# A change to a kernel

A Trainium2 kernel in raw Bass. Each change is traced through the code before it is run; then its result is given, and at the end why.

## The inputs

From the reference program:

~~~python
kernel_name = 'mk_macaron_d1_jaxref_r4_5dcc6d'
~~~

The reference program's inputs, by name, type and shape:

~~~text
L0_attn_x: float32 [2, 2048, 256]
L0_attn_Wq: float32 [256, 256]
L0_attn_bq: float32 [256]
L0_attn_Wk: float32 [256, 256]
L0_attn_bk: float32 [256]
L0_attn_Wv: float32 [256, 256]
L0_attn_bv: float32 [256]
L0_attn_Wo: float32 [256, 256]
L0_attn_bo: float32 [256]
L0_ffn_router_w: float32 [4, 256]
L0_ffn_rn_g: float32 [256]
L0_ffn_rn_b: float32 [256]
L0_ffn_w1: float32 [4, 256, 512]
L0_ffn_ln_g: float32 [4, 512]
L0_ffn_ln_b: float32 [4, 512]
L0_ffn_w2: float32 [4, 512, 256]
L0_ffn_on_g: float32 [256]
L0_ffn_on_b: float32 [256]
~~~

## The kernel

This version passes the check below. Parts that the changes do not touch are left out, as marked.

~~~python
from contextlib import ExitStack
import concourse.bass as bass
from concourse import mybir
ALU = mybir.AluOpType
ACT = mybir.ActivationFunctionType
AX = mybir.AxisListType
F32 = mybir.dt.float32
F16 = mybir.dt.float16
U32 = mybir.dt.uint32
I32 = mybir.dt.int32
RMAX = bass.bass_isa.ReduceOp.max
P = 128
# ... lines 13 to 20 left out
def macaron_kernel(nc, x, Wq, bq, Wk, bk, Wv, bv, Wo, bo, router_w, rn_g, rn_b, w1, ln_g, ln_b, w2, on_g, on_b, out):
    NB, T, D = x.shape
    E, _, H = w1.shape
    NT = NB * T // P
    KC = D // P
# ... lines 26 to 35 left out
    NJ = 2 * GT + E - 1
    R_HS, R_HT, R_Y, R_C = 4, 4, 3, 2
    x_t = x.rearrange("b (n p) d -> p (b n) d", p=P)
    out_t = out.rearrange("b (n p) d -> p (b n) d", p=P)
    slots_in = [nc.dram_tensor(f"slots_in{b}", (NJ * P, 2 * D), F16).ap() for b in range(2)]
    slots_out = [nc.dram_tensor(f"slots_out{b}", (NJ * P, D), F32).ap() for b in range(2)]
    with ExitStack() as ctx:
        def sb(name, shape, dt=F32):
            return ctx.enter_context(nc.sbuf_tensor(name, shape, dt))
        def sem(name):
            return ctx.enter_context(nc.semaphore(name))
        bank = [ctx.enter_context(nc.psum_tensor(f"bank{i}", [P, 512], F32)) for i in range(8)]
        X = sb("X", [P, NT, D])
        w1h = sb("w1h", [P, E, KC, H], F16)
        w1l = sb("w1l", [P, E, KC, H], F16)
        w2h = sb("w2h", [P, E, HC, D], F16)
        w2l = sb("w2l", [P, E, HC, D], F16)
        gramh = sb("gramh", [P, KC, E, D], F16)
        graml = sb("graml", [P, KC, E, D], F16)
        routw = sb("routw", [P, KC, 2 * E], F16)
# ... lines 56 to 59 left out
        ident16 = sb("ident16", [P, P], F16)
        upper16 = sb("upper16", [P, P], F16)
        ones16 = sb("ones16", [P, P], F16)
# ... lines 63 to 65 left out
        before = sb("before", [P, E, E])
        after = sb("after", [P, E, E])
        jrow = sb("jrow", [P, NJ])
        area = sb("area", [P, 101 * 256])
# ... lines 70 to 89 left out
        hrow = at_kb(58, [GT, 2, D], F16)
        hTa = at_kb(74, [2, 2 * KC, P], F16)
        hs = at_kb(76, [R_HS, 2, D], F16)
        hT = at_kb(80, [R_HT, 2 * KC, P], F16)
        h2 = at_kb(84, [2, D])
        Rh = at_kb(86, [2, HC, P], F16)
        Rl = at_kb(88, [2, HC, P], F16)
        ysb = at_kb(90, [R_Y, D])
        yA = at_kb(93, [R_C, D])
        yB = at_kb(95, [R_C, D])
        acc = at_kb(97, [R_C, D])
        junk = at_kb(99, [D], F16)
        wqkv = at_kb(0, [4, KC, D])
        sm = at_kb(0, [NG, 4, P])
        shl = at_kb(8, [2, 2, NG, 4, P], F16)
        ktok = at_kb(24, [2, 2, TB, D], F16)
        vtok = at_kb(32, [2, 2, TB, D], F16)
        qx = at_kb(40, [HPC, KC, 2, BT], F16)
# ... lines 108 to 110 left out
        qp = at_kb(84, [KC, 2, BT], F16)
        kp = at_kb(88, [2, KC, 2, BT], F16)
# ... lines 113 to 140 left out
        wTh = sb("wTh", [P, 3, KC, D], F16)
        wTl = sb("wTl", [P, 3, KC, D], F16)
# ... lines 143 to 155 left out
        h = sb("h", [P, TB, D])
        lga = sb("lga", [P, GT, E])
        lgc = sb("lgc", [P, GT, E])
        lgd = sb("lgd", [P, GT, E])
        lmax = sb("lmax", [P, GT])
        ex = sb("ex", [P, GT, E])
        choice = sb("choice", [P, 1024])
        gt, ge, picks = choice[:, 0:256], choice[:, 256:512], choice[:, 512:768]
        gt, ge = (a.rearrange("p (t e f) -> p t e f", e=E, f=E) for a in (gt, ge))
        rank = sb("rank", [P, GT, E])
        pick, picked = (picks[:, k * 128:(k + 1) * 128].rearrange("p (k t e) -> p k t e", k=2, e=E) for k in range(2))
        m01 = sb("m01", [P, GT, E], F16)
        es = sb("es", [P, GT, E])
        tot = sb("tot", [P, 2, GT])
        den = sb("den", [P, GT])
        rden = sb("rden", [P, GT])
        pre = sb("pre", [P, GT + 1, E])
        ntl = sb("ntl", [P, E])
        first = sb("first", [P, E])
        slot = sb("slot", [P, GT, E])
        posf = sb("posf", [P, 2, GT])
        pos = sb("pos", [P, 2, 2, GT], U32)
        gate = sb("gate", [P, 2, 2, GT])
        ecmp = sb("ecmp", [P, NJ, E - 1])
        esum = sb("esum", [P, NJ])
        etab = sb("etab", [P, 2, NJ], I32)
        var = sb("var", [P, 4])
        vare = sb("vare", [P, 4])
        stds = sb("stds", [P, 4, 2])
        expo = sb("expo", [P, 2])
        s12 = sb("s12", [P, 2, 2], F16)
        ast = sb("ast", [P, 2, 6])
        amv = sb("amv", [P, 2, 2])
        ave = sb("ave", [P, 2])
        ars = sb("ars", [P, 2])
        ost = sb("ost", [P, TB, 6])
        xf = sb("xf", [P, 12, TB])
        ors, onr = xf[:, 10], xf[:, 11]
        hTh = sb("hTh", [P, 2, KC, BT], F16)
        hTl = choice[:, :].bitcast(F16).rearrange("p (b c t) -> p b c t", b=2, c=KC)
        l_att = sem("l_att")
        l_w1 = [sem(f"l_w1_{e}") for e in range(E)]
        l_x = [sem(f"l_x{k}") for k in range(NBLK)]
# ... lines 199 to 204 stand in the diff
        zeroed = [sem(f"slots_cleared{b}") for b in range(2)]
        s_out = sem("stored")
        (p_id, p_m, p_ws, p_c, p_mx, p_mxa, p_q, p_gam, p_w1g, p_w1h, p_w1l, p_w2s, p_w2h, p_w2l, p_wt, p_wtc, p_g,
         p_gh, p_gl, p_rt, p_rc, p_rw, p_as, p_zero, p_on) = (sem("p_" + n) for n in (
            "id", "m", "ws", "c", "mx", "mxa", "q", "gam", "w1g", "w1h", "w1l", "w2s", "w2h", "w2l", "wt", "wtc", "g",
            "gh", "gl", "rt", "rc", "rw", "as", "zero", "on"))
        (r_mv, r_rs, r_nr, r_v2, r_r2, r_h, r_hh, r_hl, r_T, r_hT, r_L, r_lgd, r_ex, r_m, r_pre, r_cnt, r_tab, r_pos, r_gate, r_xb) = (
# ... lines 212 to 220 stand in the diff
        (s_mv, s_rs, s_h, s_T, s_hTh, s_hTl) = (sem("o_" + n) for n in (
            "stats", "rstd", "rows", "rows_T_psum", "rows_T_high", "rows_T_low"))
        (a_zero, a_mask, a_w, a_wh, a_wl, a_qk, a_qf, a_qh, a_kh, a_qp, a_kl, a_kt, a_kth, a_ktl, a_v, a_vf,
         a_vh, a_vl, a_xb, a_s, a_sm, a_sh, a_sl, a_sll, a_y, a_ysb, a_yt, a_ytc, a_wo, a_x, a_dz, a_dzm, a_z) = (
            sem("a_" + n) for n in (
            "queries_cleared", "state_cleared", "weights_T_psum", "weights_high", "weights_low", "qk_psum", "qk_copied",
            "q_high", "k_high", "q_parts", "k_parts", "ktok_psum", "ktok_high", "ktok_low", "v_psum",
            "v_copied", "v_high", "v_low", "bias_added", "scores_psum", "scores_masked", "scores_high", "scores_low",
            "last_scores_low",
            "y_psum", "y_copied", "yT_psum", "yT_copied", "proj_psum", "x_updated", "kv_psum", "kv_masked",
            "kv_added"))
        a_qx = [sem(f"a_q_expanded{half}") for half in range(2)]
        dve_done = sem("dve_done")
        pool_done = sem("pool_done")
        block = ctx.enter_context(nc.Block())
        def wait(eng, s, value):
            if value > 0:
                eng.wait_ge(s, value)
        def uses(n, r, size):
            return (n - r + size - 1) // size
        class Steps:
            def __init__(self, eng, s, at=0):
                self.eng, self.s, self.at = eng, s, at
            def __call__(self, ins):
                ins.then_inc(self.s, 1)
                self.at = self.at + 1
                self.eng.wait_ge(self.s, self.at)
        SF = 2 * NJ
        A_AT, CHAIN_AT, C_AT = 2, GT + 4, NJ + 3
        def group(S):
            return S // NJ, S % NJ
        @block.sync
        def _(sp):
            def load_x(k):
                sp.dma_start(X[:, k * TB:(k + 1) * TB, :], x_t[:, k * TB:(k + 1) * TB, :]).then_inc(l_x[k], 16)
            load_x(0)
            for e in range(E):
                sp.dma_start(w128[:, e], w1[e, P:P + 1].to_broadcast([P, H])).then_inc(l_w128, 16)
            for e in range(E):
                sp.dma_start(w1r[:, e], w1[e].rearrange("(c p) n -> p c n", p=P)).then_inc(l_w1[e], 16)
            for k in range(1, GQ):
                load_x(k)
            for e in range(0, E, 2):
                sp.dma_start(w2r[:, e:e + 2], w2[e:e + 2].rearrange("e (c p) n -> p e c n", p=P)).then_inc(l_w2, 16)
            sp.wait_ge(p_ws, E)
            sp.dma_start(betR[:, :, :].rearrange("p e n -> p (e n)"),
                         ln_b.rearrange("(a e) n -> a (e n)", a=1)).then_inc(l_bet, 16)
            def clear(b):
                sp.wait_ge(p_zero, 1)
                sp.dma_start(slots_in[b].rearrange("(j p) d -> p j d", p=P),
                             hT[:, 0].rearrange("p c t -> p (c t)").unsqueeze(1).to_broadcast([P, NJ, 2 * D])
                             ).then_inc(zeroed[b], 16)
            clear(0)
            for k in range(GQ, NBLK):
                load_x(k)
            for d, v in ((ong, on_g), (onb, on_b)):
                sp.dma_start(d[:, :], v.rearrange("(a n) -> a n", a=1).to_broadcast([P, D])).then_inc(l_on, 16)
            clear(1)
            for k, v in enumerate((bq, bk)):
                sp.dma_start(bqk[:, k, :], v.rearrange("(c p) -> p c", p=P),
                             allow_slow_non_contiguous=True).then_inc(l_att, 16)
            for d, v in ((bvB, bv), (boB, bo)):
                sp.dma_start(d[:, :], v.rearrange("(a n) -> a n", a=1).to_broadcast([P, D])).then_inc(l_att, 16)
            sp.wait_ge(p_w1g, E)
            for k, w in enumerate((Wq, Wk, Wv, Wo)):
                sp.dma_start(wqkv[:, k], w.rearrange("(c p) n -> p c n", p=P)).then_inc(l_att, 16)
            def load_slots(S):
                G, J = group(S)
                if J == 0:
# ... lines 290 to 299 stand in the diff
                if J == 0 and G >= 2:
                    sp.wait_ge(c_acc, GT * (G - 1))
                sp.dma_start(slots_out[G % 2][J * P:(J + 1) * P, :], ysb[:, S % R_Y]).then_inc(st_y[S % R_Y], 16)
            def mixture(f):
# ... lines 304 to 314 stand in the diff
                    cols = slice(part * BT // 2, (part + 1) * BT // 2)
                    wait(sp, a_s, NG * TB * (n - 1) + NG * 2 * (part + 1))
                    for j in range(HPC):
                        rows = slice(j * HD, (j + 1) * HD)
                        sp.dma_start(qx[rows, j, :, :, cols], qp[rows, :, :, cols]).then_inc(a_qx[part], 16)
            mixture(0)
            sp.wait_ge(a_zero, 1)
            for n in range(NBLK):
                expand(n)
            mixture(1)
            for i in range(NT):
                sp.wait_ge(c_x, NT + i + 1)
                sp.dma_start(out_t[:, i, :], X[:, i, :]).then_inc(s_out, 16)
            sp.wait_ge(s_out, 16 * NT)
        @block.gpsimd
        def _(pool):
            step = Steps(pool, pool_done)
            step(pool.memset(identf[:, :], 0.0))
            step(pool.affine_select(out=identf[:, :], in_=identf[:, :], compare_op=ALU.not_equal, fill=1.0,
                                    base=0, pattern=[[-1, P]], channel_multiplier=1))
            pool.memset(ones, 1.0).then_inc(p_id, 1)
            for j, c in enumerate((128.0, 128.0, 1024.0, 32768.0, 1024.0, 32768.0)):
                pool.memset(capn[:, j:j + 1], c).then_inc(p_id, 1)
            def less_row(e):
                pool.wait_ge(l_w1[e], 16)
                if e == 0:
                    pool.wait_ge(l_w128, 16 * E)
                pool.tensor_tensor(w1r[:, e], w1r[:, e], w128[:, e].unsqueeze(1).to_broadcast([P, KC, H]),
                                   ALU.subtract).then_inc(p_ws, 1)
            for e in range(E):
                less_row(e)
            pool.memset(hT[:, 0].rearrange("p c t -> p (c t)"), 0.0).then_inc(p_zero, 1)
            for k, v in enumerate((0.5, 1.0 / D, EPS, -1.0)):
                step(pool.memset(consts[:, k], v))
            step(pool.memset(nhalf[:, :], -0.5))
            step(pool.tensor_copy(ident16[:, :], identf[:, :]))
            step(pool.memset(ones16[:, :], 1.0))
            step(pool.memset(upper16[:, :], 1.0))
            step(pool.affine_select(out=upper16[:, :], in_=upper16[:, :], compare_op=ALU.is_gt, fill=0.0,
                                    base=0, pattern=[[1, P]], channel_multiplier=-1))
            step(pool.memset(expo[:, 0:1], 0.5))
            step(pool.memset(expo[:, 1:2], -0.5))
            step(pool.memset(before[:, :, :], 1.0))
            step(pool.affine_select(out=before[:, :, :], in_=before[:, :, :], compare_op=ALU.is_ge, fill=0.0,
                                    base=-1, pattern=[[1, E], [-1, E]], channel_multiplier=0))
            step(pool.tensor_scalar(after[:, :, :], before[:, :, :], -1.0, 1.0, ALU.mult, ALU.add))
            step(pool.iota(jrow[:, :], pattern=[[1, NJ]], base=0, channel_multiplier=0,
                           allow_small_or_imprecise_dtypes=True))
            pool.tensor_copy(upper16[:, 0:1], upper16[:, 0:1]).then_inc(p_id, 1)
            pool.wait_ge(p_mx, 1)
            pool.partition_all_reduce(mxa[:, :], mx[:, :], P, RMAX).then_inc(p_mxa, 1)
            def w1_low(e):
                pool.wait_ge(p_w1h, e + 1)
                pool.tensor_tensor(w1l[:, e], w1r[:, e], w1h[:, e], ALU.subtract).then_inc(p_w1l, 1)
            def w2_low(e):
                pool.wait_ge(p_w2h, e + 1)
                pool.tensor_tensor(w2l[:, e], w2r[:, e], w2h[:, e], ALU.subtract).then_inc(p_w2l, 1)
            def scatter(G):
                pool.wait_ge(r_pos, G + 1)
                pool.wait_ge(r_hl, GT * (G + 1))
                if G < 2:
                    pool.wait_ge(zeroed[G], 16)
                else:
                    pool.wait_ge(b_h2, NJ * (G - 1))
                for t in range(GT):
                    for k in range(2):
                        pool.indirect_dma_start(slots_in[G % 2],
                                                bass.IndirectOffsetOnAxis(pos[:, G % 2, k, t:t + 1], 0),
                                                hrow[:, t].rearrange("p c d -> p (c d)"), None
                                                ).then_inc(sc_h[G % 2], 16)
            def quad_rstd(Q):
                pool.wait_ge(r_mv, Q + 1)
                pool.tensor_tensor(xrs[:, Q % GQ], xve[:, Q % GQ], nhalf[:, :], ALU.pow).then_inc(r_rs, 1)
            def quad_again(Q):
                pool.wait_ge(r_v2, Q + 1)
                cols = slice(Q % GQ * TB, (Q % GQ + 1) * TB)
                pool.tensor_tensor(r2[:, cols], r2t[:, Q % GQ], nhalf[:, :], ALU.pow).then_inc(r_r2, 1)
            def slot_std(S):
                pool.wait_ge(b_ve, S + 1)
                wait(pool, b_Y, S - 3)
                k = S % 4
                pool.tensor_tensor(stds[:, k], vare[:, k:k + 1].to_broadcast([P, 2]), expo[:, :],
                                   ALU.pow).then_inc(b_sd, 1)
# ... lines 398 to 407 left out
            def gather(i):
                G, t = i // GT, i % GT
                if t == 0:
                    for r in range(R_Y):
                        pool.wait_ge(st_y[r], 16 * uses(NJ * (G + 1), r, R_Y))
                wait(pool, c_acc, i - R_C + 1)
                for k, d in enumerate((yA, yB)):
# ... lines 415 to 417 left out
            def mixture(f):
# ... lines 419 to 433 left out
                S0 = f * SF
                slot_std(S0)
                slot_std(S0 + 1)
                for s in range(SF):
# ... lines 438 to 440 left out
                    if s + 2 < SF:
                        slot_std(S0 + s + 2)
# ... lines 443 to 478 left out
            def add_bias(n):
                wait(pool, s_h, n + 1)
                xt = X[:, n * TB:(n + 1) * TB, :]
                pool.tensor_tensor(xt, xt, boB[:, :].unsqueeze(1).to_broadcast([P, TB, D]),
# ... lines 483 to 533 left out
        def _(dve):
# ... lines 535 to 562 left out
            def bc(a):
                return a.unsqueeze(2).to_broadcast([P, GT, E])
            def logits(G):
# ... lines 566 to 570 left out
                step(dve.tensor_tensor(lgc[:, :, :], lga[:, :, :], routc[:, :].unsqueeze(1).to_broadcast([P, GT, E]),
# ... lines 572 to 574 left out
            def choose(G):
                dve.wait_ge(r_ex, G + 1)
                other = ex[:, :, :].unsqueeze(2).to_broadcast([P, GT, E, E])
                own = ex[:, :, :].unsqueeze(3).to_broadcast([P, GT, E, E])
                dve.tensor_tensor(gt, other, own, ALU.is_gt)
                step(dve.tensor_tensor(ge, other, own, ALU.is_ge))
                for m, mask in ((gt, after), (ge, before)):
                    last = dve.tensor_tensor(m, m,
                                             mask[:, :, :].unsqueeze(1).to_broadcast([P, GT, E, E]), ALU.mult)
# ... lines 584 to 590 left out
            def gates(G):
# ... lines 592 to 601 left out
                step(dve.tensor_tensor(picked, pick,
                                       es[:, :, :].unsqueeze(1).to_broadcast([P, 2, GT, E]), ALU.mult))
                dve.tensor_reduce(gate[:, b], picked, AX.X, ALU.add).then_inc(r_gate, 1)
            def positions(G):
# ... lines 606 to 616 left out
                dve.tensor_tensor(ecmp[:, :, :], jrow[:, :].unsqueeze(2).to_broadcast([P, NJ, E - 1]),
                                  first[:, 1:E].unsqueeze(1).to_broadcast([P, NJ, E - 1]), ALU.is_ge)
                step(dve.scalar_tensor_tensor(out=slot[:, :, :],
                                              in0=first[:, :].unsqueeze(1).to_broadcast([P, GT, E]),
                                              scalar=float(P), in1=pre[:, 0:GT, :], op0=ALU.mult, op1=ALU.add))
                step(dve.tensor_tensor(picked, pick,
                                       slot[:, :, :].unsqueeze(1).to_broadcast([P, 2, GT, E]), ALU.mult))
# ... lines 624 to 627 left out
            def twice_low(S):
                dve.wait_ge(l_hs[S % R_HS], 16 * (S // R_HS + 1))
                wait(dve, b_var, S - 1)
                dve.scalar_tensor_tensor(out=h2[:, S % 2], in0=hs[:, S % R_HS, 1], scalar=2.0,
                                         in1=hs[:, S % R_HS, 0], op0=ALU.mult, op1=ALU.add).then_inc(b_h2, 1)
            def variance(S):
                k = slice(S % 4, S % 4 + 1)
                dve.wait_ge(b_U, S + 1)
                dve.wait_ge(b_h2, S + 1)
                dve.tensor_tensor_reduce(out=junk, in0=bank[5][:, 0:D], in1=h2[:, S % 2], scale=1.0, scalar=0.0,
                                         op0=ALU.mult, op1=ALU.add, accum_out=var[:, k]).then_inc(b_var, 1)
                dve.wait_ge(b_var, S + 1)
                wait(dve, b_sd, S - 3)
                dve.tensor_scalar(vare[:, k], var[:, k], 0.0, epsq, ALU.max, ALU.add).then_inc(b_ve, 1)
            def std_parts(S):
                dve.wait_ge(b_sd, S + 1)
                wait(dve, b_sdT, S - 1)
                sd = stds[:, S % 4, 0:1]
                step(dve.tensor_scalar(s12[:, S % 2, 0:1], sd, 1.0 / STD_SHIFT, None, ALU.mult))
                dve.scalar_tensor_tensor(out=s12[:, S % 2, 1:2], in0=sd, scalar=1.0 / STD_SHIFT,
                                         in1=s12[:, S % 2, 0:1], op0=ALU.mult, op1=ALU.subtract).then_inc(b_s12, 1)
            def std_row(S):
                dve.wait_ge(b_sdT, S + 1)
                dve.tensor_copy(hT[0:1, S % R_HT, 1::2, :],
                                bank[4][0:1, D:D + P].bitcast(F16).rearrange("p (k t) -> p k t", k=2)
                                ).then_inc(b_sdr, 1)
            def relu_low(S):
                dve.wait_ge(b_Rh, S + 1)
                dve.scalar_tensor_tensor(out=Rl[:, S % 2].rearrange("p k t -> p (k t)"), in0=bank[S % 2][:, :],
                                         scalar=0.0, in1=Rh[:, S % 2].rearrange("p k t -> p (k t)"),
                                         op0=ALU.max, op1=ALU.subtract).then_inc(b_Rl, 1)
# ... lines 659 to 679 left out
            def weights():
# ... lines 681 to 732 left out
                def with_gamma(e):
                    dve.wait_ge(p_wt, 2 * e + 2)
                    dve.wait_ge(p_gam, 1)
                    step(dve.tensor_tensor(w1r[:, e], w1r[:, e], gamB[:, e, :].unsqueeze(1).to_broadcast([P, KC, H]),
# ... lines 737 to 776 left out
            def mixture(f):
                G, S0, S1 = 2 * f, f * SF, (f + 1) * SF
# ... lines 779 to 792 left out
                for k in range(2):
                    twice_low(S0 + k)
                    variance(S0 + k)
                twice_low(S0 + 2)
                std_parts(S0)
                std_row(S0)
                for S in range(S0, S1):
                    s = S - S0
                    if S + 1 < S1:
                        std_parts(S + 1)
                    if S + 3 < S1:
# ... lines 804 to 813 left out
                    if S + 2 < S1:
                        variance(S + 2)
                    if S + 1 < S1:
                        std_row(S + 1)
# ... lines 818 to 885 left out
            def values(n):
                wait(dve, a_kt, 2 * n + 2)
                wait(dve, a_kl, n + 1)
                for j in range(2):
                    wait(dve, a_v, 2 * n + (j + 1))
                    dve.scalar_tensor_tensor(out=vf[:, 2 * j:2 * j + 2],
                                             in0=bank[6 + j][:, :].rearrange("p (t d) -> p t d", t=2), scalar=aev,
                                             in1=bvB[:, :].unsqueeze(1).to_broadcast([P, 2, D]),
# ... lines 894 to 897 left out
            def mask_scores(c, g):
# ... lines 899 to 903 left out
                dve.scalar_tensor_tensor(out=sm[:, g], in0=bank[g][:, :].rearrange("p (j t) -> p j t", j=4),
                                         scalar=S_SHIFT, in1=causal[:, :].unsqueeze(1).to_broadcast([P, 4, P]),
# ... lines 906 to 915 left out
            def mask_kv(c):
                wait(dve, a_dz, c + 1)
                wait(dve, a_z, c)
                dve.scalar_tensor_tensor(out=dz, in0=bank[5][:, 0:D].rearrange("p (c v) -> p c v", c=KC),
                                         scalar=S_SHIFT, in1=sameh[:, :].unsqueeze(1).to_broadcast([P, KC, P]),
# ... lines 921 to 951 left out
                            if t == 1:
                                hT_low(n + 1)
                            if t == 2:
                                ktok_low(n + 1)
                            if t == 3:
                                value_low(n + 1)
                        if more:
                            last_score_low(c + 1)
                        mask_kv(c)
                        if t == 1 and not last:
                            query_low(n + 1)
                        if t == 2 and not last:
                            values(n + 1)
                update_x(NT - 1)
            mixture(0)
            attention()
            mixture(1)
        @block.scalar
        def _(act):
            act.dma_start(gamB[:, :, :].rearrange("p e n -> p (e n)"),
                          ln_g.rearrange("(a e) n -> a (e n)", a=1).to_broadcast([P, E * H])).then_inc(l_gam, 16)
            act.dma_start(rw[:, :], router_w).then_inc(l_rw, 16)
            for d, v in ((gamx, ln_g), (betx, ln_b)):
                act.dma_start(d[:, :], v.rearrange("e n -> (e n)").rearrange("(p k) -> p k", p=P)).then_inc(l_bet, 16)
            for d, v in ((rngc, rn_g), (rnbc, rn_b)):
                act.dma_start(d[:, :], v.rearrange("(c p) -> p c", p=P), allow_slow_non_contiguous=True).then_inc(l_rw, 16)
            def rows(i):
                Q, t = i // TB, i % GT
                b, k = Q % GQ, i % TB
                act.wait_ge(r_nr, Q + 1)
                wait(act, r_hl, i - TB + 1)
                act.activation(h[:, k, :], X[:, i % NT, :], ACT.Identity,
                               bias=xnr[:, b, k:k + 1], scale=xrs[:, b, k:k + 1])
                G = i // GT
                if t == 0 and G >= 1:
                    act.wait_ge(sc_h[(G - 1) % 2], 16 * 2 * GT * ((G - 1) // 2 + 1))
                act.activation(hrow[:, t, 0], X[:, i % NT, :], ACT.Identity,
                               bias=xnr[:, b, k:k + 1], scale=xrs[:, b, k:k + 1]).then_inc(r_hh, 1)
            def rows_T(i):
                act.wait_ge(r_T, i + 1)
                wait(act, r_L, i - 1)
                act.activation(hTa[:, i % 2].rearrange("p c t -> p (c t)"), bank[6][:, 0:D].bitcast(F16),
                               ACT.Copy).then_inc(r_hT, 1)
# ... lines 995 to 1005 stand in the diff
                act.activation(Rh[:, S % 2].rearrange("p k t -> p (k t)"), bank[S % 2][:, :],
                               ACT.Relu).then_inc(b_Rh, 1)
            def scale_out(S):
                act.wait_ge(b_O, S + 1)
                act.wait_ge(b_sd, S + 1)
                wait(act, st_y[S % R_Y], 16 * (S // R_Y))
                act.activation(ysb[:, S % R_Y], bank[2 + S % 2][:, 0:D], ACT.Copy,
                               scale=stds[:, S % 4, 1:2]).then_inc(b_Y, 1)
            def first_weighted(i):
                r, G = i % R_C, i // GT
                act.wait_ge(g_y[r], 32 * (i // R_C + 1))
                act.wait_ge(r_gate, G + 1)
                wait(act, c_x, i - R_C + 1)
                act.activation(acc[:, r], yA[:, r], ACT.Copy,
                               scale=gate[:, G % 2, 0, i % GT:i % GT + 1]).then_inc(c_ya, 1)
            def w2_high(e):
                act.wait_ge(p_q, 2)
                act.activation(w2r[:, e], w2r[:, e], ACT.Copy, scale=q2).then_inc(p_w2s, 1)
                act.wait_ge(p_w2s, e + 1)
                act.activation(w2h[:, e], w2r[:, e], ACT.Copy).then_inc(p_w2h, 1)
            def weights():
                def centre(e):
                    act.wait_ge(p_m, e + 1)
                    for c in range(KC):
                        act.activation(w1r[:, e, c, :], w1r[:, e, c, :], ACT.Identity,
                                       bias=nmean[:, e * KC + c:e * KC + c + 1]).then_inc(p_c, 1)
                def w1T_copy(e):
                    for b in range(2):
                        act.wait_ge(p_wt, 2 * e + b + 1)
                        if e >= 2 and b == 0:
                            act.wait_ge(p_g, e - 1)
                        act.activation(w1T[:, e % 2, 2 * b:2 * b + 2, :].rearrange("p c n -> p (c n)"),
                                       bank[2 * (e % 2) + b][:, :], ACT.Copy).then_inc(p_wtc, 1)
                def gram_high(e):
                    act.wait_ge(p_g, e + 1)
                    act.activation(gramh[:, :, e, :], bank[4 + e % 2][:, :].rearrange("p (c n) -> p c n", c=KC),
                                   ACT.Copy, scale=gscale).then_inc(p_gh, 1)
                def w1_high(e):
                    act.wait_ge(p_w1g, e + 1)
                    act.activation(w1h[:, e].rearrange("p c n -> p (c n)"), w1r[:, e].rearrange("p c n -> p (c n)"),
                                   ACT.Copy).then_inc(p_w1h, 1)
                centre(0)
                centre(1)
                w1T_copy(0)
                centre(2)
                centre(3)
                w1T_copy(1)
                act.wait_ge(l_gam, 16)
                act.wait_ge(p_q, 1)
                act.activation(gamB[:, :, :], gamB[:, :, :], ACT.Copy, scale=q1).then_inc(p_gam, 1)
                gram_high(0)
                w1T_copy(2)
                w1_high(0)
                gram_high(1)
                w1T_copy(3)
                w1_high(1)
                gram_high(2)
                w1_high(2)
                gram_high(3)
                w1_high(3)
            def route(G):
                for t in range(GT + 1):
                    if t < GT:
                        rows(GT * G + t)
                    if t >= 1:
                        rows_T(GT * G + t - 1)
                exps(G)
            def mixture(f):
                G, S0, S1 = 2 * f, f * SF, (f + 1) * SF
                if f == 0:
                    weights()
                    route(0)
                    for e in range(E):
# ... lines 1079 to 1092 stand in the diff
                    if 1 <= t <= GT:
                        rows_T(GT * (G + 1) + t - 1)
                    if s == CHAIN_AT:
                        exps(G + 1)
                    relu_high(S)
                    t = s - C_AT - 2
                    if 0 <= t < GT:
                        first_weighted(GT * G + t)
                scale_out(S1 - 2)
                scale_out(S1 - 1)
                for t in range(GT):
                    first_weighted(GT * (G + 1) + t)
            def h_rows(n, tiles):
                if tiles[0] == 0:
                    wait(act, s_rs, n + 1)
                    wait(act, s_T, KC * n)
                for t in tiles:
                    last = act.activation(h[:, t, :], X[:, n * TB + t, :], ACT.Identity,
                                          bias=onr[:, t:t + 1], scale=ors[:, t:t + 1])
                if tiles[-1] == TB - 1:
                    last.then_inc(s_h, 1)
            def hT_high(n):
                for c in range(KC):
                    wait(act, s_T, KC * n + (c + 1))
                    act.activation(hTh[:, n % 2, c, :], bank[6 + c][:, :], ACT.Copy).then_inc(s_hTh, 1)
            def weight_high(k):
                act.wait_ge(a_w, k + 1)
                src = bank[6 + k % 2][:, :]
                if k < 3:
                    act.activation(wTh[:, k].rearrange("p c n -> p (c n)"), src, ACT.Copy, scale=qa).then_inc(a_wh, 1)
                else:
                    act.activation(woT[:, :, :].rearrange("p c n -> p (c n)"), src, ACT.Copy).then_inc(a_wh, 1)
            def qk_copy(n, k, dst):
                if k == 1:
                    wait(act, a_vl, n)
                for c in range(KC):
                    wait(act, a_qk, 4 * n + (2 * k + c + 1))
                    act.activation(dst[:, c], bank[6 + c][:, :], ACT.Identity, bias=bqk[:, k, c:c + 1],
                                   scale=aev).then_inc(a_qf, 1)
            def query_high(n):
                for part in range(2):
                    wait(act, a_qx[part], NX * n)
                wait(act, a_qf, 4 * n + 2)
                act.activation(qp[:, :, 0], qf[:, n % 2], ACT.Copy).then_inc(a_qh, 1)
            def key_high(n):
                wait(act, a_qf, 4 * n + 4)
                act.activation(kp[:, n % 2, :, 0], kf, ACT.Copy).then_inc(a_kh, 1)
            def ktok_high(n):
                for j in range(2):
                    wait(act, a_kt, 2 * n + (j + 1))
                    act.activation(ktok[:, n % 2, 0, 2 * j:2 * j + 2].rearrange("p t d -> p (t d)"),
                                   bank[6 + j][:, :], ACT.Copy).then_inc(a_kth, 1)
            def value_high(n):
                wait(act, a_vf, 2 * n + 2)
                act.activation(vtok[:, n % 2, 0], vf, ACT.Copy).then_inc(a_vh, 1)
            def score_high(c, g):
                wait(act, a_sm, NG * c + (g + 1))
                wait(act, a_y, c - 1)
                act.activation(shl[:, c % 2, 0, g], sm[:, g], ACT.Copy).then_inc(a_sh, 1)
            def y_copy(c):
                wait(act, a_y, c + 1)
                wait(act, a_yt, c)
                act.activation(ysb_a, bank[4][:, 0:D], ACT.Copy, scale=iys).then_inc(a_ysb, 1)
            def yT_copy(c):
                wait(act, a_yt, c + 1)
                wait(act, a_wo, c)
                act.activation(yT, bank[4][:, 0:D].rearrange("p (c t) -> p c t", c=KC),
                               ACT.Copy).then_inc(a_ytc, 1)
# ... lines 1161 to 1206 left out
        def _(pe):
# ... lines 1208 to 1236 left out
                w1_gram(0)
                w1_T(2)
                w1_gram(1)
                w1_T(3)
                w1_gram(2)
                pe.wait_ge(p_rw, 1)
                pe.wait_ge(p_wtc, 2 * E)
                for c in range(KC):
                    last = pe.matmul(bank[3][:, 0:E], rnbB[:, c, :], rwT[:, c, :], start=(c == 0), stop=(c == KC - 1))
                last.then_inc(p_rt, 1)
                w1_gram(3)
            def rows_T(i):
                pe.wait_ge(r_hl, i + 1)
                wait(pe, r_hT, i)
                if i == 0:
                    pe.wait_ge(p_id, 1 + 6 + 1)
                o = bank[6][:, 0:D].bitcast(F16)
                t = i % GT
                for k in range(2):
                    for c in range(KC):
                        j = 2 * k + c
                        last = pe.transpose(o[:, j * P:(j + 1) * P], hrow[:, t, k, c * P:(c + 1) * P], ident16[:, :])
                last.then_inc(r_T, 1)
            def router(i):
                G, t = i // GT, i % GT
                pe.wait_ge(r_hT, i + 1)
                if t == 0:
                    wait(pe, r_cnt, G)
                o = bank[7][:, t * E:(t + 1) * E]
                a = hTa[:, i % 2]
                for c in range(KC):
                    pe.matmul(o, a[:, c], routw[:, c, 0:E], start=(t == 0 and c == 0), stop=False,
                              skip_group_check=True)
                    pe.matmul(o, a[:, c], routw[:, c, E:2 * E], start=False, stop=False, skip_group_check=True)
                    last = pe.matmul(o, a[:, KC + c], routw[:, c, 0:E], start=False, stop=(c == KC - 1),
                                     skip_group_check=True)
                last.then_inc(r_L, 1)
            def prefix(G):
                pe.wait_ge(r_m, G + 1)
                o = bank[7][:, P:P + (GT + 1) * E].rearrange("p (t e) -> p t e", e=E)
                pe.matmul(o[:, 0:GT, :], upper16[:, :], m01[:, :, :], start=True, stop=False, skip_group_check=True)
                for t in range(GT):
                    last = pe.matmul(o[:, t + 1:GT + 1, :], ones16[:, :],
# ... lines 1280 to 1303 stand in the diff
                o = bank[5][:, 0:D]
                for c in range(KC):
                    pe.matmul(o, hT[:, S % R_HT, c], gramh[:, c, bass.ds(e, 1), :], start=(c == 0), stop=False)
                    last = pe.matmul(o, hT[:, S % R_HT, c], graml[:, c, bass.ds(e, 1), :], start=False,
                                     stop=(c == KC - 1))
# ... lines 1309 to 1315 stand in the diff
                last.then_inc(b_sdT, 1)
            def layer1(S, e):
                pe.wait_ge(b_sdr, S + 1)
                wait(pe, b_Rl, S - 1)
                if S == 0:
                    pe.wait_ge(p_w1l, E)
                a = hT[:, S % R_HT]
                for m in range(HC):
                    o = bank[S % 2][:, m * P:(m + 1) * P]
                    cols = slice(m * P, (m + 1) * P)
                    for c in range(KC):
                        pe.matmul(o, w1h[:, bass.ds(e, 1), c, cols], a[:, c], start=(c == 0), stop=False)
                        pe.matmul(o, w1h[:, bass.ds(e, 1), c, cols], a[:, KC + c], start=False, stop=False)
                        last = pe.matmul(o, w1l[:, bass.ds(e, 1), c, cols], a[:, c], start=False, stop=(c == KC - 1))
                last.then_inc(b_A, 1)
            def layer2(S, e):
                pe.wait_ge(b_Rl, S + 1)
                wait(pe, b_Y, S - 1)
                if S == 0:
                    pe.wait_ge(p_w2l, E)
                o = bank[2 + S % 2][:, 0:D]
                for k in range(HC):
                    pe.matmul(o, Rh[:, S % 2, k], w2h[:, bass.ds(e, 1), k, :], start=(k == 0), stop=False)
                    pe.matmul(o, Rh[:, S % 2, k], w2l[:, bass.ds(e, 1), k, :], start=False, stop=False)
                    last = pe.matmul(o, Rl[:, S % 2, k], w2h[:, bass.ds(e, 1), k, :], start=False,
                                     stop=(k == HC - 1))
                last.then_inc(b_O, 1)
            def route(G):
                for t in range(GT + 1):
                    if t < GT:
                        rows_T(GT * G + t)
                    if t >= 1:
                        router(GT * G + t - 1)
                prefix(G)
            def mixture(f):
                G, S0, S1 = 2 * f, f * SF, (f + 1) * SF
# ... lines 1352 to 1369 stand in the diff
                    if S + 2 < S1:
                        e[S + 2] = expert(S + 2)
                        gram(S + 2, e[S + 2])
                    layer1(S, e[S])
                    if 1 <= t <= GT:
                        router(GT * (G + 1) + t - 1)
                    if S + 1 < S1:
                        std_T(S + 1)
                    if s >= 1:
                        layer2(S - 1, e[S - 1])
                    if s == CHAIN_AT:
                        prefix(G + 1)
                layer2(S1 - 1, e[S1 - 1])
            def rows_out_T(n):
                wait(pe, s_h, n + 1)
                wait(pe, a_vf, 2 * n)
                for c in range(KC):
                    for t in range(TB):
                        last = pe.transpose(bank[6 + c][:, t * P:(t + 1) * P], h[:, t, c * P:(c + 1) * P], identf[:, :])
                    last.then_inc(s_T, 1)
            def weight_T(k):
                if k >= 2:
                    pe.wait_ge(a_wl, k - 1)
                for c in range(KC):
                    for o in range(KC):
                        last = pe.transpose(bank[6 + k % 2][:, c * D + o * P:c * D + (o + 1) * P],
                                            wqkv[:, k, o, c * P:(c + 1) * P], identf[:, :])
                last.then_inc(a_w, 1)
            def split_product(o, lhs, rhs, start, stop, **kw):
                (lh, ll), (rh, rl) = lhs, rhs
                pe.matmul(o, lh, rh, start=start, stop=False, **kw)
                pe.matmul(o, lh, rl, start=False, stop=False, **kw)
                return pe.matmul(o, ll, rh, start=False, stop=stop, **kw)
            def queries_keys(n):
                par = n % 2
                for k in range(2):
                    for m in range(KC):
                        if k == 0:
                            wait(pe, s_hTl, KC * n + KC)
                        else:
                            wait(pe, a_qf, 4 * n + (m + 1))
                        cols = slice(m * P, (m + 1) * P)
                        for c in range(KC):
                            last = split_product(bank[6 + m][:, :],
# ... lines 1414 to 1553 left out
~~~

## The check

Each version is built for the chip and then run in the instruction-level simulator with its race detector on. The run must end, and the outputs must be finite and agree with the reference within bounds. A version can fail by a data race, a semaphore race, a deadlock, NaN or inf, wrong values, a read of memory that it has not written, or a refusal by the build. The simulator fills memory that was never written with NaN and refuses most reads of bytes that still belong to an earlier tile.

## Change 1, to the kernel above

~~~diff
--- before.py
+++ after.py
@@ -199,6 +199,7 @@
         l_w128, l_w2, l_gam, l_bet, l_rw, l_on = (sem(n) for n in (
             "l_w128", "l_w2", "l_gam", "l_bet", "l_rw", "l_on"))
         l_hs = [sem(f"l_slots{r}") for r in range(R_HS)]
+        l_hT = [sem(f"l_slots_T{r}") for r in range(R_HT)]
         st_y = [sem(f"stored_slots{r}") for r in range(R_Y)]
         g_y = [sem(f"gathered{r}") for r in range(R_C)]
         sc_h = [sem(f"scattered{b}") for b in range(2)]
@@ -212,9 +213,9 @@
             sem("r_" + n) for n in (
                 "stats", "rstd", "norm_ready", "var_again", "rstd_again", "rows", "rows_high", "rows_low", "rows_T_psum", "rows_T", "logits_psum", "logits_less_max",
                 "exp", "chosen", "prefix_psum", "prefix_copied", "expert_table", "positions", "gates", "x_with_bias"))
-        (b_T, b_hT, b_h2, b_U, b_var, b_ve, b_sd, b_s12, b_sdT, b_sdr, b_A, b_Rh, b_Rl, b_O, b_Y) = (
+        (b_h2, b_U, b_var, b_ve, b_sd, b_s12, b_sdT, b_sdr, b_A, b_Rh, b_Rl, b_O, b_Y) = (
             sem("b_" + n) for n in (
-                "slots_T_psum", "slots_T", "h2", "gram_psum", "var", "var_guarded", "stds", "std_parts", "std_T_psum", "std_row",
+                "h2", "gram_psum", "var", "var_guarded", "stds", "std_parts", "std_T_psum", "std_row",
                 "hid_psum", "relu_high", "relu_low", "out_psum", "out_scaled"))
         (c_ya, c_acc, c_mv, c_rs, c_x) = (sem("c_" + n) for n in (
             "first_weighted", "summed", "stats", "rstd", "x_updated"))
@@ -290,10 +291,14 @@
                     sp.wait_ge(sc_h[G % 2], 16 * 2 * GT * (G // 2 + 1))
                 if S < R_HS:
                     sp.wait_ge(zeroed[0], 16)
-                wait(sp, b_T, S - R_HS + 1)
                 wait(sp, b_h2, S - R_HS + 1)
                 sp.dma_start(hs[:, S % R_HS].rearrange("p c d -> p (c d)"),
                              slots_in[G % 2][J * P:(J + 1) * P, :]).then_inc(l_hs[S % R_HS], 16)
+            def load_slots_T(S):
+                G, J = group(S)
+                wait(sp, b_A, S - R_HT + 1)
+                sp.dma_start_transpose(hT[:, S % R_HT], slots_in[G % 2][J * P:(J + 1) * P, :]
+                                       ).then_inc(l_hT[S % R_HT], 16)
             def store_slots(S):
                 G, J = group(S)
                 sp.wait_ge(b_Y, S + 1)
@@ -304,11 +309,13 @@
                 S0, S1 = f * SF, (f + 1) * SF
                 for S in range(S0, S0 + 4):
                     load_slots(S)
+                    load_slots_T(S)
                 for S in range(S0, S1 + 2):
                     if S - 2 >= S0:
                         store_slots(S - 2)
                     if S + 4 < S1:
                         load_slots(S + 4)
+                        load_slots_T(S + 4)
             def expand(n):
                 wait(sp, a_qp, n + 1)
                 for part in range(2):
@@ -995,11 +1002,6 @@
             def exps(G):
                 act.wait_ge(r_lgd, G + 1)
                 act.activation(ex[:, :, :], lgd[:, :, :], ACT.Exp).then_inc(r_ex, 1)
-            def slots_T(S):
-                act.wait_ge(b_T, S + 1)
-                wait(act, b_A, S - R_HT + 1)
-                act.activation(hT[:, S % R_HT].rearrange("p c t -> p (c t)"), bank[4][:, 0:D].bitcast(F16),
-                               ACT.Copy).then_inc(b_hT, 1)
             def relu_high(S):
                 act.wait_ge(b_A, S + 1)
                 wait(act, b_O, S - 1)
@@ -1079,14 +1081,10 @@
                         w2_high(e)
                 else:
                     route(G)
-                for S in range(S0, S0 + 3):
-                    slots_T(S)
                 for S in range(S0, S1):
                     s = S - S0
                     if s >= 2:
                         scale_out(S - 2)
-                    if S + 3 < S1:
-                        slots_T(S + 3)
                     t = s - A_AT
                     if 0 <= t < GT:
                         rows(GT * (G + 1) + t)
@@ -1280,24 +1278,13 @@
                                      m01[:, t:t + 1, :].to_broadcast([P, GT - t, E]), start=False,
                                      stop=(t == GT - 1), skip_group_check=True)
                 last.then_inc(r_pre, 1)
-            def slots_T(S):
-                pe.wait_ge(l_hs[S % R_HS], 16 * (S // R_HS + 1))
-                wait(pe, b_hT, S)
-                wait(pe, b_sdr, S - 2)
-                o = bank[4][:, 0:D].bitcast(F16)
-                for k in range(2):
-                    for c in range(KC):
-                        j = 2 * k + c
-                        last = pe.transpose(o[:, j * P:(j + 1) * P], hs[:, S % R_HS, k, c * P:(c + 1) * P],
-                                            ident16[:, :])
-                last.then_inc(b_T, 1)
             def expert(S):
                 G, J = group(S)
                 if J == 0:
                     pe.wait_ge(r_tab, G + 1)
                 return pe.value_load(etab[0:1, G % 2, J:J + 1], min_val=0, max_val=E - 1)
             def gram(S, e):
-                pe.wait_ge(b_hT, S + 1)
+                pe.wait_ge(l_hT[S % R_HT], 16 * (S // R_HT + 1))
                 wait(pe, b_var, S)
                 if S == 0:
                     pe.wait_ge(p_gl, E)
@@ -1309,7 +1296,7 @@
                 last.then_inc(b_U, 1)
             def std_T(S):
                 pe.wait_ge(b_s12, S + 1)
-                pe.wait_ge(b_hT, min(S + 3, (S // SF + 1) * SF))
+                wait(pe, b_sdr, S)
                 o = bank[4][0:1, D:D + P].bitcast(F16)
                 for k in range(2):
                     last = pe.transpose(o[:, k * P:(k + 1) * P], s12[:, S % 2, k:k + 1], ident16[:, :])
@@ -1352,18 +1339,13 @@
                 if f == 0:
                     weights()
                 route(G)
-                slots_T(S0)
-                slots_T(S0 + 1)
                 e = {S0: expert(S0)}
                 gram(S0, e[S0])
-                slots_T(S0 + 2)
                 e[S0 + 1] = expert(S0 + 1)
                 gram(S0 + 1, e[S0 + 1])
                 std_T(S0)
                 for S in range(S0, S1):
                     s = S - S0
-                    if S + 3 < S1:
-                        slots_T(S + 3)
                     t = s - A_AT
                     if 1 <= t <= GT:
                         rows_T(GT * (G + 1) + t - 1)
~~~

### Trace

**Step 1. The hunks.**
- Hunk 1 adds four semaphores, `l_hT[0..3]`.
- Hunk 2 drops `b_T` and `b_hT` from a name tuple and its string list.
- Hunk 3 drops `wait(sp, b_T, S - R_HS + 1)` from `load_slots` and adds `load_slots_T`, a DMA transpose from `slots_in` (DRAM) into `hT[:, S % 4]`.
- Hunk 4 calls it after each `load_slots` in the sync mixture.
- Hunks 5 and 6 remove the ACT `slots_T` (bank 4 to `hT`) and its calls.
- Hunk 7 removes the PE `slots_T`; `gram` now waits `l_hT`.
- Hunk 8 changes a wait of `std_T` from `b_hT` to `b_sdr`.
- Hunk 9 removes the PE calls.

**Step 2. Names.** The tuple had 15 names and 15 strings; `b_T`/`slots_T_psum` and `b_hT`/`slots_T` leave, so 13 remain on each side, paired from `b_h2`/`h2` on. No printed line still uses the removed names. DVE lines 804 to 813 are unseen, so nothing is claimed for them.

**Step 3. Shapes.** `picks` gives 128 = 2·GT·E and `gt` gives 256 = GT·E·E, so E = 4, GT = 16, NJ = 35, SF = 70. `bank[4][:, 0:D].bitcast(F16)` held four 128-column blocks, so D = 256 and KC = 2. The source is [128, 512] F16 and the destination [128, 4, 128] F16: 65,536 elements each. The old result was hT[p, j, t] = hs[t, j·128 + p]. A transpose of 512 columns cut into 128-row blocks gives the same, with blocks 0 and 1 the high part and 2 and 3 the low. F16 loses nothing either way.

**Step 4. Is the operand legal?** The Trainium skill's DMA page asks for HWDGE, an SBUF destination, a 2-byte dtype, a partition dimension that is a multiple of 16, and 32-byte alignment. The queue is SP, `hT` is SBUF at 80 KB of `area`, the slot step is 1,024 bytes, the dtype is F16 and 128 divides by 16. Whether the builder takes a three-dimensional destination for 512 columns is not printed; this stays a residual risk.

The same page warns that two transposing streams corrupt each other. Every printed DMA transpose is on SP; the pool's scatter is a plain indirect DMA. That warning is not triggered.

**Step 5. DRAM read after scatter.** For S = 0, SP runs `sp.wait_ge(sc_h[G % 2], 16 * 2 * GT * (G // 2 + 1))`, that is 512 on `sc_h[0]`, in `load_slots(0)` before `load_slots_T(0)`. All 32 scatters have landed. Later J on the same queue follow that wait in program order; S = 35 meets `sc_h[1]` in the same way. Unscattered rows were zeroed, and `scatter` itself waits on `zeroed[G]`, so no NaN enters.

**Step 6. DRAM write after the new read.** `scatter(2)` waits `b_h2` at 35, and that does not follow `load_slots_T`. Could it overwrite `slots_in[0]` early? Its rows come from X after attention, and X comes from mixture 0's sums. Those need `gather`, which waits `st_y`, then `b_Y`, `b_O`, `layer1`, `gram`, and `l_hT` for every slot. The longer chain orders it; `scatter(3)` on `slots_in[1]` is ordered likewise.

**Step 7. Reuse of `hT` slots.** For S = 4, `wait(sp, b_A, S - R_HT + 1)` is `b_A >= 1`, so `layer1(0)` has finished reading slot 0. `gram(0)` and `std_row(0)` precede it: `layer1` waits `b_sdr >= 1`. For S = 37 the value is 34; for S = 69 it is 66, `layer1(65)`. All correct.

`std_row(S)` writes partition 0 of blocks 1 and 3. It follows `b_sdT`, `b_s12`, `b_sd`, `b_ve`, `b_var`, `b_U`, hence `gram(S)` and the DMA's full count. The overwrite comes after both, as required.

**Step 8. Semaphore `l_hT`.** `gram(S)` waits 16·(S // 4 + 1): S = 0 gives 16, S = 4 gives 32, S = 69 gives 288 on `l_hT[1]`. The next increment on a ring slot is issued after `b_A` of its predecessor, which is after that predecessor's `gram` wait. One transfer per semaphore is in flight, so no count can be met early. `layer1` needs no wait of its own because `b_sdr` covers it.

**Step 9. `hs` without `b_T`.** Its remaining printed reader is `twice_low`, which increments `b_h2`. `wait(sp, b_h2, S - R_HS + 1)` stays and protects the reload.

**Step 10. Bank 4.** ACT no longer reads it in the mixture. `std_T(S)` writes row 0 at D:D+P; `std_row(S-1)` is its earlier reader, and `wait(pe, b_sdr, S)` closes it. At S = 0, ACT's `gram_high` reads of bank 4 precede ACT's `route(0)`, hence the scatter, `gram(0)` and `b_s12`. At S = 70, attention's `y_copy` and `yT_copy` precede ACT's `route(2)` in its FIFO, and the same chain holds.

**Step 11. Deadlock.** SP at trip S waits `b_Y >= S - 1`, then `b_A >= S + 1`. PE reaches `layer1(S)` after `gram(S+2)`, whose transpose was issued at trip S - 2 or in the opening four. `layer2(S-2)` runs in trip S - 1. At trip 31, S + 4 = 35 waits for scatter 1; its prefix is at s = 20, and slots to 34 are already issued. Scaled outputs need store S - 3, issued earlier. No cycle appears.

**Step 12. The zero source.** `clear(1)` reads `hT[:, 0]`, and `load_slots_T(0)` writes it; SP's visible wait is `zeroed[0]`, not `zeroed[1]`. Is that a race? Both transfers are on the SP queue with a 128-partition outer dimension. The DMA page says that on a queue of one engine, a completed later descriptor guarantees that earlier ones finished reading, though nothing orders different engines. The old ACT write followed `l_hs` from a load on that queue behind `clear(1)`, also with no printed wait on `zeroed[1]`. So the pair is not closed by a semaphore: it rests on queue order and on a long gap, during which all x, attention weights and routing pass. This remains the chief doubt.

**Step 13. Aliases at 80 to 84 KB.** In mixture 1 the new write follows `sc_h`, which follows PE's `prefix(2)`, DVE's positions and ACT's rows, all behind attention in their queues. In mixture 0 the weight-phase layout is left out, so nothing is claimed there.

**Step 14. Weighing.** No certain fault is found. The possible ones are a race on `hT[:, 0]` against `clear(1)`, then a build refusal of the transpose's shape. The riskiest new access is the DMA write of a reused `hT` slot, closed by `wait(sp, b_A, S - R_HT + 1)`. The forecast is a pass.

Verdict before the run: it passes the check (chance of passing: 62 in 100).

### Result

The version failed with a data race.

~~~text
RaceCondition: Single-core race (core 0)
WRITE(area) without proper synchronization with prior op READ(area) that updates slots_cleared1 to 16, but this WRITE only waited on slots_cleared1 >= 0. Both are SDMA packets (numbered per (queue, engine) ring, over the whole run, in the order their producers registered them): prior is packets on HWDGE queue of SP (qSPDynamicHW) engines 0,1,2,3,4,5,6,7,8,9,10,11,12,13,14,15 (#22 on engine 0); current is packets on HWDGE queue of SP (qSPDynamicHW) engines 0,1,2,3,4,5,6,7,8,9,10,11,12,13,14,15 (#32 on engine 0): the two DMAs spray these bytes over their engines differently (or the simulator doe [cut]
Prior Instruction I-77 :  SP DMACopy wait:S[p_zero]>=1 out=[dt.float16@slots_in1_set:[[512, 128], [65536, 35], [1, 512]]] in=[dt.float16@area_set+40960:[[51712, 128], [0, 35], [1, 512]]] queue=qSPDynamicHW mode=Copy oob_is_err=True cce_op=AluOpType.bypass single_packet=False ant_dge_precooked=True  update:S[slots_cleared1]+=16
Current Instruction I-90 :  SP DmaTransposeAnt out=[dt.float16@area_set+40960:[[51712, 128], [128, 4], [1, 128]]] in=[dt.float16@slots_in0_set:[[512, 128], [1, 512]]] tile_src_rows=16 tile_src_cols=128  update:S[l_slots_T0]+=16
~~~

## Trying a fix

Step 12 found this. I-77 is `clear(1)`, reading slot 0 of `hT` and raising `slots_cleared1`; I-90 is `load_slots_T(0)`, writing it after waiting on `slots_cleared1` for 0. Engines are unordered, so queue order fails; the transpose must wait for `zeroed[1]` at 16. The message is cut.

~~~diff
--- before.py
+++ after.py
@@ -298,4 +298,6 @@
                 G, J = group(S)
                 wait(sp, b_A, S - R_HT + 1)
+                if S == 0:
+                    sp.wait_ge(zeroed[1], 16)
                 sp.dma_start_transpose(hT[:, S % R_HT], slots_in[G % 2][J * P:(J + 1) * P, :]
                                        ).then_inc(l_hT[S % R_HT], 16)
~~~

At 16 on `zeroed[1]` every engine of `clear(1)` has finished, so its read of `hT[:, 0]` precedes the transpose; `clear(0)` is covered by `zeroed[0]` in `load_slots(0)`. Later writes of slot 0 follow on SP. `clear(1)` is issued earlier and needs only `p_zero`, so no deadlock arises. Any weight-phase aliases of slots 1 to 3 would lie in left-out lines, and the transposed values remain unproved, but a pass is likelier than not. Chance of passing: 80 in 100.

The patched version passed the check.

The run confirms that the wait for 16 on `zeroed[1]` ends the race and that no other fault shows in the check; the patched version was not run on a chip. It cures the fault and keeps the whole change. It gives up any overlap of `clear(1)` with the first transpose. "Later writes of slot 0 follow on SP" is incomplete: `std_row(0)` writes it on DVE, behind `l_hT[0]`.

## Why change 1 failed

The deciding rule comes from the DMA page of the Trainium skill: nothing orders DMAs across engines. Within one ring a later write does come after an earlier read, but the first reason that the message gives is that the two transfers spray these bytes over their engines differently; the alternative that it goes on to name is cut off.

Before the change, ACT wrote `hT` after `b_T`, hence after `l_hs[0]` had reached 16. That load stood behind `clear(1)` on the SP rings, so its completion likely covered the earlier read.

On a chip the order is truly missing. Visible harm is unclear: the gap is long, and mixed rows would be finite fillers in slots that no gather fetches (not run).

The trace in hindsight. Step 12 found the exact pair and then let it go: "it rests on queue order and on a long gap". Without a completion wait, queue order helps only where both transfers put the same bytes on the same engine. The step noted that nothing orders different engines, yet did not check this, though one transfer reads a broadcast and the other is a transpose. A gap in time orders nothing, and the step overstated it: every `load_x` stands before `clear(1)` on SP.

The step also treated the old ACT write as equally unprotected. `pe.wait_ge(l_hs[S % R_HS], 16 * (S // R_HS + 1))` in the removed `slots_T` was a completion wait, and the change took it off the path to the write.

Step 14 still said "No certain fault is found". It called the write of a reused `hT` slot the riskiest access, while the fault lay in the first write of slot 0, which `wait(sp, b_A, S - R_HT + 1)` does not guard. Step 4's doubt about the destination shape did not materialise: the patched version was built and passed. Of the deciding steps, 7 and 8 hold.

To carry over. When a compute write into a buffer becomes a DMA write, list the earlier DMAs that touch that buffer and find, for each, a completion wait that orders it before the new DMA is issued. A shared queue takes the place of that wait only for an earlier read whose bytes both DMAs move through the same engine, and never for an earlier write.
